# A change to a kernel

A Trainium2 kernel in raw Bass. Each change is traced through the code before it is run; then its result is given, and at the end why.

## The inputs

The reference program's inputs, by name, type and shape:

~~~text
x: float32 [6250, 128]
src: int32 [106250]
dst: int32 [106250]
edge_attr_32: float32 [106250, 32]
edge_weight: float32 [106250]
L0_gnn_w1: float32 [128, 128]
L0_gnn_b1: float32 [128]
L0_gnn_w2: float32 [128, 128]
L0_gnn_b2: float32 [128]
L1_gnn_weight: float32 [128, 128]
L1_gnn_att: float32 [1, 4, 64]
L1_gnn_bias: float32 [128]
L2_gnn_W1_w: float32 [128, 128]
L2_gnn_W1_b: float32 [128]
L3_gnn_Wq: float32 [128, 128]
L3_gnn_bq: float32 [128]
L3_gnn_Wk: float32 [128, 128]
L3_gnn_bk: float32 [128]
L3_gnn_Wv: float32 [128, 128]
L3_gnn_bv: float32 [128]
L3_gnn_We: float32 [32, 128]
L3_gnn_Wskip: float32 [128, 128]
L3_gnn_bskip: float32 [128]
~~~

## The kernel

This version passes the check below. Parts that the changes do not touch are left out, as marked.

~~~python
from contextlib import ExitStack
import numpy as np
import concourse.bass as bass
import concourse.mybir as mybir
F32 = mybir.dt.float32
BF16 = mybir.dt.bfloat16
I32 = mybir.dt.int32
ALU = mybir.AluOpType
ACT = mybir.ActivationFunctionType
AX_X = mybir.AxisListType.X
P = 128
N_NODES = 6250
N_EDGES = 106250
D = 128
HEADS = 4
HC = D // HEADS
EDGE_DIM = 32
CHUNK = P
GROUP = 8
CHUNKS = -(-N_EDGES // (CHUNK * GROUP)) * GROUP
GROUPS = CHUNKS // GROUP
E_PAD = CHUNKS * CHUNK
RING = 4
ROUNDS = GROUPS // RING
HALF = GROUP // 2
TILES = 52
N_PAD = TILES * P
# ... lines 28 to 31 left out
SUPERS = 8
ROWS = CHUNKS // SUPERS
SUPER_GROUPS = ROWS // GROUP
# ... lines 35 to 40 left out
    def sb(self, ctx, name, shape, dt=F32):
        return ctx.enter_context(self.nc.sbuf_tensor(name, shape, dt))
    def ps(self, ctx, name, shape):
        return ctx.enter_context(self.nc.psum_tensor(name, shape, F32))
    def sem(self, name):
        return self.nc.alloc_semaphore(name)
def wide(ap, n):
    return ap.unsqueeze(2).to_broadcast([ap.shape[0], ap.shape[1], n])
def along(ap, k):
    return ap.unsqueeze(1).to_broadcast([ap.shape[0], k, ap.shape[1]])
def load_bases(eng, regs, base_row, first):
    eng.load(regs, base_row[0:1, bass.ds(first, GROUP)])
    return [eng.snap(r, min_val=0, max_val=N_NODES) for r in regs]
class Kept:
    def __init__(self, core, ctx):
        def sb(name, shape, dt=F32):
            return core.sb(ctx, name, shape, dt)
        self.ident = sb("ident", [P, P])
        self.iota = sb("iota", [P, P])
        self.iota_p = sb("iota_p", [P, 1])
        self.src = sb("src_index", [P, CHUNKS + RING * GROUP], I32)
        self.local = sb("local_dst", [P, CHUNKS + HALF])
        self.base_row = sb("base_row", [1, CHUNKS], I32)
# ... lines 64 to 76 left out
        self.local_rows = dram("local_rows", P, CHUNKS, BF16)
# ... lines 78 to 95 left out
def set_up(core, k, x, src_cols, dst_cols, base_row):
    nc = core.nc
    with ExitStack() as ctx:
        def sb(name, shape, dt=F32):
            return core.sb(ctx, name, shape, dt)
# ... lines 101 to 115 left out
        seen = sb("seen", [P, TILES])
# ... lines 117 to 124 left out
        step = core.sem("setup_vector_step")
# ... lines 126 to 135 left out
        half = CHUNKS // 2
# ... lines 137 to 148 left out
        def _(pool):
# ... lines 150 to 155 left out
            nc.gpsimd.affine_select(out=k.ident[:], in_=k.ident[:], compare_op=ALU.not_equal, fill=1.0,
                                    base=0, pattern=[[-1, P]], channel_multiplier=1).then_inc(made, 1)
# ... lines 158 to 223 left out
def sum_over_edges(core, k, name, table, width, acc, kinds):
    nc = core.nc
    with ExitStack() as ctx:
        rows = core.sb(ctx, f"{name}_rows", [P, RING, GROUP, width])
        index = core.sb(ctx, f"{name}_index", [P, RING, GROUP], I32)
        hot = core.sb(ctx, f"{name}_hot", [P, 2, HALF, P])
        sums = [core.ps(ctx, f"{name}_sums{h}", [P, kinds, HALF, P]) for h in range(2)]
# ... lines 231 to 233 left out
        hot_ready = core.sem(f"{name}_hot_ready")
        summed = core.sem(f"{name}_summed")
        added = core.sem(f"{name}_added")
        FREE, EMPTY = 2 * RING, 2 * HALF
# ... lines 238 to 257 left out
        def _(pe):
            pe.sem_inc(summed, FREE)
            with pe.Fori(0, ROUNDS) as i:
                for r in range(RING):
                    pe.wait_ge(landing[r], i * 16 * GROUP + 16 * GROUP)
                    for h in range(2):
                        pe.wait_ge(hot_ready, i * 2 * RING + (2 * r + h + 1))
                        pe.wait_ge(added, i * 2 * RING * HALF + ((2 * r + h) * HALF + HALF))
                        for c in range(HALF):
                            row = rows[:, r, HALF * h + c, :]
# ... lines 268 to 275 left out
        def _(dve):
            base = [dve.alloc_register(f"{name}_base{c}") for c in range(GROUP)]
            def make_hot(first, h):
                nc.vector.tensor_tensor(hot[:, h, :, :], wide(k.local[:, bass.ds(first, HALF)], P),
                                        along(k.iota[:], HALF), ALU.is_equal).then_inc(hot_ready, 1)
            nc.vector.memset(acc, 0.0).then_inc(added, EMPTY)
            make_hot(0, 0)
            with dve.Fori(0, ROUNDS) as i:
                for r in range(RING):
                    first_node = load_bases(dve, base, k.base_row, i * RING * GROUP + r * GROUP)
                    for h in range(2):
# ... lines 287 to 290 left out
                        for c in range(HALF):
                            dve.wait_ge(added, i * 2 * RING * HALF + (EMPTY + n * HALF + c))
                            at = first_node[HALF * h + c]
                            window = acc[:, :, bass.ds(at, P)]
# ... lines 295 to 299 left out
        self.sem, self.steps = core.sem(name), steps
# ... lines 301 to 308 left out
def propagate_nodes(core, k, acc, table):
    nc = core.nc
    with ExitStack() as ctx:
        features = core.sb(ctx, "hop_features", [P, QUAD * P])
        weighted = core.sb(ctx, "hop_weighted", [P, QUAD, D])
# ... lines 314 to 338 left out
        def _(dve):
# ... lines 340 to 345 left out
            with dve.Fori(0, QUADS) as i:
# ... lines 347 to 353 left out
                nc.vector.tensor_tensor(scaled, scaled, weighted[:], ALU.add).then_inc(mixed.sem, 1)
                mixed.wait(dve, i, 3)
        @block.sync
        def _(sp):
            with sp.Fori(0, QUADS) as i:
                mixed.wait(sp, i, 3)
                sp.dma_start(rows_of(table, i), k.scaled[:, bass.ds(i * QUAD, QUAD), :]).then_inc(stored, 16)
            sp.wait_ge(stored, 16 * QUADS)
class Norm:
# ... lines 363 to 370 left out
    def vector(self, dve, i, vector, v, scalar, s):
# ... lines 372 to 377 left out
        dve.sem_inc(self.held, 1)
# ... lines 379 to 388 left out
    def scalar(self, act, i, vector, v, scalar):
        vector.wait(act, i, v + 2)
        self.nc.scalar.activation(self.deviation[:], self.mean_var[:, :, 1], ACT.Sqrt,
                                  bias=self.eps[:]).then_inc(scalar.sem, 1)
def leave_l0(core, k, ins, acc, x_out, table, dst_table):
    nc = core.nc
    WT = D + 2 * HEADS
    with ExitStack() as ctx:
        def sb(name, shape, dt=F32):
            return core.sb(ctx, f"l0_{name}", shape, dt)
# ... lines 399 to 427 left out
        def _(sp):
# ... lines 429 to 433 left out
            sp.dma_start(att[:].rearrange("p h s c -> p (h s c)"),
                         ins["L1_gnn_att"].rearrange("a h c -> a (h c)").to_broadcast([P, 2 * D])).then_inc(loaded, 16)
            stored.start(sp)
            with sp.Fori(0, QUADS) as i:
# ... lines 438 to 441 left out
                sp.dma_start(rows_of(dst_table, i), h[:, :, D + HEADS:WT]).then_inc(stored.sem, 16)
            stored.wait_before(sp, QUADS, 48)
        @block.vector
        def _(dve):
# ... lines 446 to 448 left out
            nc.vector.tensor_scalar(half_dinv[:], k.dinv[:], 0.5, None, ALU.mult).then_inc(ready, 1)
            dve.wait_ge(loaded, 96)
            heads = w_heads[:, 0:D].rearrange("p (h c) -> p h c", h=HEADS)
            for s in range(2):
                nc.vector.tensor_tensor(product[:], heads, att[:, :, s, :], ALU.mult).then_inc(ready, 1)
                dve.wait_ge(ready, 4 + 2 * s)
                nc.vector.tensor_reduce(w_heads[:, D + HEADS * s:D + HEADS * (s + 1)], product[:], AX_X,
                                        ALU.add).then_inc(ready, 1)
# ... lines 457 to 459 left out
            nc.vector.tensor_tensor(b12[:], w_ps[0:1, D:2 * D], b2[:], ALU.add).then_inc(ready, 1)
# ... lines 461 to 463 left out
            with dve.Fori(0, QUADS) as i:
                tiles = bass.ds(i * QUAD, QUAD)
                T.wait(dve, i, 1)
                nc.vector.tensor_tensor(mix[:], nodes[:], k.scaled[:, tiles, :], ALU.add).then_inc(V.sem, 1)
                V.wait(dve, i, 1)
                nc.vector.tensor_tensor(mix[:], mix[:], wide(half_dinv[:, tiles], D), ALU.mult).then_inc(V.sem, 1)
                V.wait(dve, i, 2)
                nc.vector.scalar_tensor_tensor(out=mix[:], in0=k.x[:, tiles, :], scalar=0.5, in1=mix[:],
                                               op0=ALU.mult, op1=ALU.add).then_inc(V.sem, 1)
                T.wait(dve, i, 3)
                stored.wait_before(dve, i, 48)
                nc.vector.tensor_tensor(z[:], out_ps[:], k.x[:, tiles, :], ALU.add).then_inc(V.sem, 1)
# ... lines 476 to 508 left out
        def _(act):
            A.start(act)
            act.wait_ge(ready, READY)
            with act.Fori(0, QUADS) as i:
                T.wait_before(act, i, 1)
                nc.scalar.copy(features[:], acc[:, 0, bass.ds(i * (QUAD * P), QUAD * P)]).then_inc(A.sem, 1)
                T.wait(act, i, 2)
                nc.scalar.activation(relu_t[:].rearrange("p (t n) -> p t n", t=QUAD), turned_ps[:],
                                     ACT.Relu).then_inc(A.sem, 1)
# ... lines 518 to 524 left out
def mark_segments(core, k, dst_line):
    nc = core.nc
    with ExitStack() as ctx:
        def sb(name, shape, dt=F32):
            return core.sb(ctx, f"mark_{name}", shape, dt)
        names = [sb(n, [ROWS, SUPERS, P], I32) for n in ("before", "here", "after")]
        values = [sb(n, [ROWS, SUPERS, P]) for n in ("before_f", "here_f", "after_f")]
        local = sb("local", [ROWS, SUPERS, P], BF16)
        row_keeps = sb("row_keeps", [ROWS, 2, SUPERS])
        level_ps = core.ps(ctx, "mark_level", [HEADS, 2, SUPERS, P])
        loaded, step, turned, stored = (core.sem(f"mark_{n}") for n in ("loaded", "step", "turned", "stored"))
# ... lines 536 to 538 left out
        def _(sp):
            for n in range(3):
                sp.dma_start(names[n][:], dst_line[n:n + E_PAD].rearrange("(s p e) -> p s e", s=SUPERS, p=ROWS)
                             ).then_inc(loaded, 16)
            sp.wait_ge(step, 4)
            sp.dma_start(k.local_rows.rearrange("(s p) e -> p s e", p=ROWS), local[:]).then_inc(stored, 16)
            sp.wait_ge(stored, 16)
        @block.vector
        def _(dve):
            dve.wait_ge(loaded, 48)
            for n in range(3):
                nc.vector.tensor_copy(values[n][:], names[n][:]).then_inc(step, 1)
            dve.wait_ge(step, 3)
            before, here, after = (v[:] for v in values)
            first = values[1][:, :, 0:1].to_broadcast([ROWS, SUPERS, P])
            nc.vector.tensor_tensor(local[:], here, first, ALU.subtract).then_inc(step, 1)
            nc.vector.tensor_tensor(k.goes_on[:], here, before, ALU.is_equal).then_inc(step, 1)
            nc.vector.tensor_tensor(k.stays[:], here, after, ALU.is_equal).then_inc(step, 1)
            nc.vector.tensor_tensor(k.ends[:], here, after, ALU.not_equal).then_inc(step, 1)
            dve.wait_ge(step, 7)
            nc.vector.tensor_scalar(k.reset[:], k.goes_on[:], -1.0, BIG, ALU.add, ALU.mult).then_inc(step, 1)
            nc.vector.tensor_reduce(row_keeps[:, 0, :], k.goes_on[:], AX_X, ALU.min).then_inc(step, 1)
            nc.vector.tensor_reduce(row_keeps[:, 1, :], k.stays[:], AX_X, ALU.min).then_inc(step, 1)
            nc.vector.memset(k.heads_on[:], 1.0).then_inc(step, 1)
            dve.wait_ge(turned, 1)
            nc.vector.tensor_copy(k.row_goes_on[:], level_ps[:, 0, :, 0:ROWS]).then_inc(step, 1)
            nc.vector.tensor_copy(k.row_stays[:], level_ps[:, 1, :, 0:ROWS]).then_inc(step, 1)
            dve.wait_ge(step, 13)
            nc.vector.tensor_scalar(k.row_reset[:], k.row_goes_on[:], -1.0, BIG, ALU.add, ALU.mult
                                    ).then_inc(step, 1)
        @block.gpsimd
        def _(pool):
            pool.wait_ge(step, 11)
            nc.gpsimd.affine_select(out=k.heads_on[:], in_=k.heads_on[:], compare_op=ALU.is_ge, fill=0.0,
                                    base=0, pattern=[[1, D]], channel_multiplier=-HC).then_inc(heads_cut, 1)
            pool.wait_ge(heads_cut, 1)
            nc.gpsimd.affine_select(out=k.heads_on[:], in_=k.heads_on[:], compare_op=ALU.is_ge, fill=0.0,
                                    base=HC - 1, pattern=[[-1, D]], channel_multiplier=HC).then_inc(heads_cut, 1)
        @block.tensor
        def _(pe):
            pe.wait_ge(step, 10)
            for kind in range(2):
                for s in range(SUPERS):
                    keeps = row_keeps[:, kind, s:s + 1].to_broadcast([ROWS, HEADS])
                    mm = nc.tensor.transpose(level_ps[:, kind, s, 0:ROWS], keeps, k.ident[0:ROWS, 0:ROWS])
            mm.then_inc(turned, 1)
class SegmentSoftmax:
# ... lines 586 to 588 left out
    def __init__(self, core, k, ctx, name, scale):
        def sb(n, shape, dt=F32):
            return core.sb(ctx, f"{name}_{n}", shape, dt)
        self.nc, self.k, self.scale = core.nc, k, scale
        self.logits = sb("logits", [P, ROWS, HEADS])
# ... lines 594 to 626 left out
    def vector(self, dve, s):
        nc, k, V, T, A = self.nc, self.k, self.V, self.T, self.A
        reset, goes_on, ends, row_reset, row_goes_on = (
            m[:, bass.ds(s, 1), :].rearrange("p a e -> p (a e)")
            for m in (k.reset, k.goes_on, k.ends, k.row_reset, k.row_goes_on))
        def scans(out, keep, x, initial, op0, op1, back=False):
            for h in range(HEADS):
# ... lines 634 to 636 left out
                first = initial if isinstance(initial, float) else initial[:, h:h + 1]
                last = nc.vector.tensor_tensor_scan(out=o, data0=a, data1=b, initial=first, op0=op0, op1=op1)
            last.then_inc(V.sem, 1)
        def both_ways(x, level, level_back, keep, row_keep, empty, op0, op1, v, t):
# ... lines 641 to 650 left out
            nc.vector.tensor_tensor(self.at_end[:], self.run[:], along(ends, HEADS), ALU.mult).then_inc(V.sem, 1)
            V.wait(dve, s, v + 5)
            scans(self.whole, stays, self.at_end, 0.0, ALU.mult, ALU.add, back=True)
# ... lines 654 to 656 left out
            nc.vector.tensor_tensor_scan(out=level_back[:, 0:ROWS][:, ::-1], data0=row_stays[:, ::-1],
                                         data1=self.level_ps[:, ::-1], initial=level_back[:, ROWS:],
                                         op0=ALU.mult, op1=ALU.add).then_inc(V.sem, 1)
# ... lines 660 to 662 left out
            scans(self.whole, stays, self.at_end, self.carried, ALU.mult, ALU.add, back=True)
        nc.vector.tensor_copy(self.stays[:], k.stays[:, bass.ds(s, 1), :].rearrange("p a e -> p (a e)")
                              ).then_inc(self.copied, 1)
        nc.vector.tensor_copy(self.row_stays[:], k.row_stays[:, bass.ds(s, 1), :].rearrange("p a e -> p (a e)")
# ... lines 667 to 671 left out
        both_ways(self.lg, self.row_max, self.row_max_back, reset, row_reset, -BIG, ALU.add, ALU.max, 1, 1)
# ... lines 673 to 678 left out
        nc.vector.tensor_tensor(self.row_sum[:, 0:1], self.row_sum[:, ROWS:], self.factor[:],
                                ALU.mult).then_inc(V.sem, 1)
        both_ways(self.lg, self.row_sum, self.row_sum_back, goes_on, row_goes_on, 0.0, ALU.mult, ALU.add, 15, 5)
# ... lines 682 to 689 left out
        nc.vector.tensor_tensor(self.lg[:], self.lg[:], self.whole[:], ALU.mult).then_inc(V.sem, 1)
        nc.vector.tensor_tensor(self.factor[:], self.factor[:], self.row_sum[:, 0:1], ALU.mult
# ... lines 692 to 696 left out
    def tensor(self, pe, s):
        nc, k, V, T, A = self.nc, self.k, self.V, self.T, self.A
        V.wait_before(pe, s, self.VECTOR_STEPS)
        for h in range(HEADS):
            mm = nc.tensor.transpose(self.rows_ps[:, h, :], self.logits[:, :, h], k.ident[:])
        mm.then_inc(T.sem, 1)
        def both_ways(level, level_back, v):
# ... lines 704 to 706 left out
            pe.sem_inc(self.held, 1)
# ... lines 708 to 711 left out
            pe.sem_inc(self.held, 1)
            nc.tensor.transpose(self.back_ps, level_back[:, 1:ROWS + 1], k.ident[0:HEADS, 0:HEADS]
                                ).then_inc(T.sem, 1)
        both_ways(self.row_max, self.row_max_back, 1)
        both_ways(self.row_sum, self.row_sum_back, 15)
        V.wait(pe, s, 31)
        nc.tensor.matmul(self.rescale_ps, k.heads_on[:], self.factor[:], start=True, stop=True)
        for h in range(HEADS):
            mm = nc.tensor.transpose(self.weights_ps[:, h, :], self.lg[:, h, :], k.ident[0:ROWS, 0:ROWS])
        mm.then_inc(T.sem, 1)
    def scalar(self, act, s):
        nc, V, T, A = self.nc, self.V, self.T, self.A
        T.wait(act, s, 1)
        nc.scalar.activation(self.lg[:], self.rows_ps, ACT.Copy, scale=self.scale).then_inc(A.sem, 1)
        V.wait(act, s, 13)
        nc.scalar.activation(self.factor[:], self.shift[:], ACT.Exp).then_inc(A.sem, 1)
        V.wait(act, s, 14)
        nc.scalar.activation(self.lg[:], self.lg[:], ACT.Exp).then_inc(A.sem, 1)
def attend(core, k, name, table, width, dst_table, dst_width, acc, scale, edge_attr_t=None, w_edge=None):
    nc = core.nc
    edges = edge_attr_t is not None
    LOOK = 4 if edges else 2
    with ExitStack() as ctx:
        def sb(n, shape, dt=F32):
            return core.sb(ctx, f"{name}_{n}", shape, dt)
        softmax = SegmentSoftmax(core, k, ctx, name, scale)
# ... lines 738 to 752 stand in the diff
        edge_ps = [core.ps(ctx, f"{name}_edge{h}", [P, HALF, D]) for h in range(2)] if edges else None
        staged = core.sem(f"{name}_staged")
# ... lines 755 to 775 stand in the diff
                superchunk(s, True, True)
            superchunk(SUPERS, False, True)
        @block.gpsimd
        def _(pool):
            def gather(i):
                for r in range(RING):
                    pool.wait_ge(staged, i * RING + (r + 1))
                    pool.sem_inc(taken, 1)
                    for c in range(GROUP):
                        nc.gpsimd.indirect_dma_start(
                            out=rows[:, r, c, :], out_offset=None, in_=table,
                            in_offset=bass.IndirectOffsetOnAxis(ap=index[:, r * GROUP + c:r * GROUP + c + 1],
                                                                axis=0)).then_inc(landing[r], 16)
                    if r > 0:
                        pool.wait_ge(landing[r - 1], i * 16 * GROUP + 16 * GROUP)
                        pool.sem_inc(landed, 1)
                    elif not isinstance(i, int):
                        pool.wait_ge(landing[RING - 1], i * 16 * GROUP)
                        pool.sem_inc(landed, 1)
            gather(0)
            with pool.Fori(1, ROUNDS) as i:
                gather(i)
            pool.wait_ge(landing[RING - 1], ROUNDS * 16 * GROUP)
            pool.sem_inc(landed, 1)
        @block.sync
        def _(sp):
# ... lines 802 to 820 stand in the diff
            def stage(group, slot):
                nc.scalar.copy(index[:, bass.ds(slot * GROUP, GROUP)], k.src[:, bass.ds(group * GROUP, GROUP)]
# ... lines 823 to 890 stand in the diff
            over_supers(pe, superchunk)
# ... lines 892 to 957 stand in the diff
                    node = dve.snap(base[0], min_val=0, max_val=N_NODES)
                    if summing:
                        dve.wait_ge(added, s * ROWS + EMPTY)
                    else:
                        dve.wait_ge(added, EMPTY)
                    column = acc[:, 0, bass.ds(node, 1)]
                    nc.vector.tensor_scalar(column, column, softmax.rescale[:], None, ALU.mult
                                            ).then_inc(rescaled, 1)
                    dve.wait_ge(rescaled, s + 1)
            over_supers(dve, superchunk)
            dve.wait_ge(added, EMPTY + CHUNKS)
def leave_l1(core, k, ins, acc, x_in, x_out, table):
    nc = core.nc
    with ExitStack() as ctx:
        def sb(name, shape, dt=F32):
            return core.sb(ctx, f"l1n_{name}", shape, dt)
        bias = sb("bias", [P, D])
        features = sb("features", [P, QUAD * P])
        x = sb("x", [P, QUAD, D])
        z = sb("z", [P, QUAD, D])
        weighted = sb("weighted", [P, QUAD, D + 1])
        norm = Norm(core, ctx, "l1n", z)
        nodes = core.ps(ctx, "l1n_nodes", [P, QUAD, D])
# ... lines 981 to 989 left out
        def _(sp):
            sp.dma_start(bias[:], ins["L1_gnn_bias"].rearrange("(a f) -> a f", a=1).to_broadcast([P, D])
# ... lines 992 to 994 left out
            def store(i):
                V.wait(sp, i, 8)
                sp.dma_start(rows_of(x_out, i), z[:]).then_inc(stored.sem, 16)
                sp.dma_start(rows_of(table, i), weighted[:]).then_inc(stored.sem, 16)
            with sp.Fori(1, QUADS) as i:
# ... lines 1000 to 1005 left out
        def _(dve):
# ... lines 1007 to 1009 left out
            with dve.Fori(0, QUADS) as i:
                inverse = wide(k.deg_inv[:, bass.ds(i * QUAD, QUAD)], D)
# ... lines 1012 to 1014 left out
                nc.vector.tensor_tensor(z[:], nodes[:], x[:], ALU.add).then_inc(V.sem, 1)
                V.wait(dve, i, 1)
                nc.vector.tensor_tensor(z[:], z[:], along(bias[:], QUAD), ALU.add).then_inc(V.sem, 1)
                norm.vector(dve, i, V, 2, A, 2)
                V.wait(dve, i, 6)
                nc.vector.tensor_tensor(weighted[:, :, 0:D], z[:], inverse, ALU.mult).then_inc(V.sem, 1)
                nc.vector.tensor_copy(weighted[:, :, D:D + 1], wide(k.deg_inv[:, bass.ds(i * QUAD, QUAD)], 1)
                                      ).then_inc(V.sem, 1)
        @block.tensor
        def _(pe):
            T.start(pe)
            with pe.Fori(0, QUADS) as i:
# ... lines 1027 to 1032 left out
        def _(act):
            A.start(act)
            act.wait_ge(ready, 1)
            with act.Fori(0, QUADS) as i:
                T.wait_before(act, i, 1)
                nc.scalar.copy(features[:], acc[:, 0, bass.ds(i * (QUAD * P), QUAD * P)]).then_inc(A.sem, 1)
                norm.scalar(act, i, V, 2, A)
def leave_l2(core, k, ins, acc, x_in, table, dst_table, x_skip):
    nc = core.nc
    with ExitStack() as ctx:
        def sb(name, shape, dt=F32):
            return core.sb(ctx, f"l2_{name}", shape, dt)
        w3t = sb("w3t", [P, D])
        bias = sb("bias", [P, D])
# ... lines 1047 to 1073 left out
        def _(sp):
            sp.dma_start(w3t[:], ins["w3_t"]).then_inc(loaded, 16)
            sp.dma_start(bias[:], ins["L2_gnn_W1_b"].rearrange("(a f) -> a f", a=1).to_broadcast([P, D])
# ... lines 1077 to 1083 left out
            def store(i):
# ... lines 1085 to 1088 left out
                sp.dma_start(rows_of(dst_table, i), heads[:, :, 2 * D:3 * D]).then_inc(stored.sem, 16)
                sp.dma_start(rows_of(x_skip[:, D:2 * D], i), heads[:, :, 3 * D:]).then_inc(stored.sem, 16)
            with sp.Fori(1, QUADS) as i:
# ... lines 1092 to 1097 left out
        def _(dve):
# ... lines 1099 to 1102 left out
            with dve.Fori(0, QUADS) as i:
                T.wait(dve, i, 1)
                dve.wait_ge(x_loaded, i * 16 + 16)
                nc.vector.tensor_tensor(cross[:], nodes[:], x[:], ALU.mult).then_inc(V.sem, 1)
                nc.vector.tensor_copy(n_sum[:], n_ps[:, 0:QUAD]).then_inc(V.sem, 1)
                stored.wait_before(dve, i, 64)
                nc.vector.tensor_tensor(z[:], x[:], along(bias[:], QUAD), ALU.add).then_inc(V.sem, 1)
                V.wait(dve, i, 3)
                nc.vector.tensor_tensor(z[:], z[:], wide(n_sum[:], D), ALU.mult).then_inc(V.sem, 1)
                V.wait(dve, i, 4)
                T.wait(dve, i, 3)
                nc.vector.tensor_tensor(z[:], z[:], out_ps[:], ALU.add).then_inc(V.sem, 1)
                V.wait(dve, i, 5)
                nc.vector.tensor_tensor(z[:], z[:], wide(k.deg_inv[:, bass.ds(i * QUAD, QUAD)], D), ALU.mult
                                        ).then_inc(V.sem, 1)
                V.wait(dve, i, 6)
                nc.vector.scalar_tensor_tensor(out=z[:], in0=z[:], scalar=0.01, in1=z[:], op0=ALU.mult,
                                               op1=ALU.max).then_inc(V.sem, 1)
                V.wait(dve, i, 7)
                nc.vector.tensor_tensor(z[:], z[:], x[:], ALU.add).then_inc(V.sem, 1)
                norm.vector(dve, i, V, 8, A, 4)
        @block.tensor
        def _(pe):
# ... lines 1126 to 1128 left out
            with pe.Fori(0, QUADS) as i:
# ... lines 1130 to 1155 left out
        def _(act):
            A.start(act)
            act.wait_ge(ready, 1)
            with act.Fori(0, QUADS) as i:
                T.wait_before(act, i, 1)
                nc.scalar.copy(features[:], acc[:, 0, bass.ds(i * (QUAD * P), QUAD * P)]).then_inc(A.sem, 1)
                nc.scalar.copy(counts[:], acc[0:1, 1, bass.ds(i * (QUAD * P), QUAD * P)]).then_inc(A.sem, 1)
# ... lines 1163 to 1170 left out
def leave_l3(core, k, acc, x_skip, out):
    nc = core.nc
    with ExitStack() as ctx:
        def sb(name, shape, dt=F32):
            return core.sb(ctx, f"l3n_{name}", shape, dt)
# ... lines 1176 to 1200 left out
        def _(dve):
            V.start(dve)
            nc.vector.memset(norm.eps[:], EPS).then_inc(ready, 1)
            with dve.Fori(0, QUADS) as i:
# ... lines 1205 to 1207 left out
                nc.vector.tensor_tensor(z[:], nodes[:], x[:, :, D:2 * D], ALU.add).then_inc(V.sem, 1)
                V.wait(dve, i, 1)
                nc.vector.scalar_tensor_tensor(out=z[:], in0=z[:], scalar=0.0, in1=x[:, :, 0:D], op0=ALU.max,
                                               op1=ALU.add).then_inc(V.sem, 1)
# ... lines 1212 to 1222 left out
        def _(act):
            A.start(act)
            act.wait_ge(ready, 1)
            with act.Fori(0, QUADS) as i:
                T.wait_before(act, i, 1)
                nc.scalar.copy(features[:], acc[:, 0, bass.ds(i * (QUAD * P), QUAD * P)]).then_inc(A.sem, 1)
                norm.scalar(act, i, V, 2, A)
def build(nc, ins, out):
    core = Core(nc)
    with ExitStack() as ctx:
        k = Kept(core, ctx)
        with ExitStack() as l0:
            k.x = core.sb(l0, "x_nodes", [P, TILES, D])
            k.scaled = core.sb(l0, "x_scaled", [P, TILES, D])
            acc = core.sb(l0, "l0_acc", [P, 1, N_PAD])
# ... lines 1238 to 1244 left out
        with ExitStack() as l1:
            acc = core.sb(l1, "l1_acc", [P, 1, N_PAD])
            attend(core, k, "l1", k.table1, D + HEADS, k.dst1, HEADS, acc[:], 1.0)
            leave_l1(core, k, ins, acc, k.x1, k.x2, k.table2)
        with ExitStack() as l2:
            acc = core.sb(l2, "l2_acc", [P, 2, N_PAD])
            sum_over_edges(core, k, "l2", k.table2, D + 1, acc[:], 2)
            leave_l2(core, k, ins, acc, k.x2, k.table3, k.dst3, k.x_skip)
        with ExitStack() as l3:
            acc = core.sb(l3, "l3_acc", [P, 1, N_PAD])
# ... lines 1255 to 1283 left out
~~~

## The check

Each version is built for the chip and then run in the instruction-level simulator with its race detector on. The run must end, and the outputs must be finite and agree with the reference within bounds. A version can fail by a data race, a semaphore race, a deadlock, NaN or inf, wrong values, a read of memory that it has not written, or a refusal by the build. The simulator fills memory that was never written with NaN and refuses most reads of bytes that still belong to an earlier tile. The race detector takes semaphore waits and drains, with what follows from them, as order. Queue order serves between TensorE's matmuls and transposes, except in the row-tile case below; on another engine it does not order a compute instruction's write after an earlier compute instruction's read, whatever the distance. It also counts as data races, when nothing orders them, two engines on one PSUM bank and 32-partition quadrant, reads included; two matmuls from different row tiles of one tiling mode into one bank and quadrant; and two Pool instructions in which different Q7 cores both read or both write the same 16 partitions, the cores being counted from each operand's start partition. A wait on an engine's compute instruction covers its earlier compute instructions. Most reads of SBUF or PSUM bytes last written under another tensor's name are refused, padding included.

## Change 1, to the kernel above

~~~diff
--- before.py
+++ after.py
@@ -738,15 +738,14 @@
         rows = sb("rows", [P, RING, GROUP, width])
         kept = sb("kept", [P, ROWS, D])
         index = sb("index", [P, RING * GROUP], I32)
-        target = sb("target", [P, 2 * HALF, dst_width])
-        local_all = sb("local_all", [P, 2, HALF * P], BF16)
-        distance = sb("distance", [P, 2, HALF * P])
-        pick = sb("pick", [P, 2, HALF, P])
+        target = sb("target", [P, 2, 2, HALF, dst_width])
+        local_all = sb("local_all", [P, 2, 2, HALF * P], BF16)
+        distance = sb("distance", [P, HALF * P])
+        pick = sb("pick", [P, 2, 2, HALF, P])
         hot = sb("hot", [P, 2, HALF, P])
         message = sb("message", [P, 2, HALF, D])
-        minus_p = sb("minus_p", [P, 1])
         key = sb("key", [P, 2, HALF, D if edges else HEADS])
-        attr = sb("attr", [EDGE_DIM, 2, HALF * P]) if edges else None
+        attr = sb("attr", [EDGE_DIM, 2, 2, HALF * P]) if edges else None
         we = sb("we", [EDGE_DIM, D]) if edges else None
         sums = [core.ps(ctx, f"{name}_sums{h}", [P, 1, HALF, P]) for h in range(2)]
         seen = [core.ps(ctx, f"{name}_seen{h}", [P, HALF, D]) for h in range(2)]
@@ -755,21 +754,31 @@
         taken = core.sem(f"{name}_taken")
         landing = [core.sem(f"{name}_landing{r}") for r in range(RING)]
         landed = core.sem(f"{name}_landed")
-        windows = [core.sem(f"{name}_windows{h}") for h in range(2)]
-        constant = core.sem(f"{name}_constant")
+        windows = [[core.sem(f"{name}_windows{w}{h}") for h in range(2)] for w in range(2)]
         we_loaded = core.sem(f"{name}_we_loaded")
         distance_ready = core.sem(f"{name}_distance")
         picked = core.sem(f"{name}_pick")
         values_kept = core.sem(f"{name}_values_kept")
         looked = core.sem(f"{name}_looked")
         logit = core.sem(f"{name}_logit_steps")
-        prepared = core.sem(f"{name}_prepared")
+        weighted = core.sem(f"{name}_weighted")
+        spread = core.sem(f"{name}_hot_distance")
+        hot_ready = core.sem(f"{name}_hot_ready")
         summed = core.sem(f"{name}_summed")
         added = core.sem(f"{name}_added")
         rescaled = core.sem(f"{name}_rescaled")
         EMPTY = 2 * HALF
         DMAS = HALF + (2 if edges else 1)
+        PAIRS = (SUPER_GROUPS - 1) // 2
         block = ctx.enter_context(nc.Block())
+        def over_groups(eng, s, group):
+            def at(g, w, n):
+                G = eng.snap(s * SUPER_GROUPS + g, min_val=0, max_val=GROUPS + SUPER_GROUPS - 1)
+                group(G, g, w, n)
+            at(0, 1, s * (PAIRS + 1))
+            with eng.Fori(0, PAIRS) as pair:
+                at(pair * 2 + 1, 0, s * PAIRS + pair)
+                at(pair * 2 + 2, 1, s * (PAIRS + 1) + (pair + 1))
         def over_supers(eng, superchunk):
             superchunk(0, True, False)
             with eng.Fori(1, SUPERS) as s:
@@ -802,19 +811,22 @@
             base = [sp.alloc_register(f"{name}_sp_base{c}") for c in range(GROUP)]
             if edges:
                 sp.dma_start(we[:], w_edge).then_inc(we_loaded, 16)
-            with sp.Fori(0, GROUPS) as i:
-                first_node = load_bases(sp, base, k.base_row, i * GROUP)
+            def load_windows(G, g, w, n):
+                first_node = load_bases(sp, base, k.base_row, G * GROUP)
                 for h in range(2):
-                    sp.wait_ge(looked, i * 2 + (h + 1))
-                    local = k.local_rows[bass.ds(i * GROUP + HALF * h, HALF), :]
-                    sp.dma_start(local_all[:, h, :], local.rearrange("(a c) e -> a (c e)", a=1)
-                                 .to_broadcast([P, HALF * P])).then_inc(windows[h], 16)
+                    sp.wait_ge(looked, G * 2 + (h + 3 if isinstance(g, int) else h + 1))
+                    local = k.local_rows[bass.ds(G * GROUP + HALF * h, HALF), :]
+                    sp.dma_start(local_all[:, w, h, :], local.rearrange("(a c) e -> a (c e)", a=1)
+                                 .to_broadcast([P, HALF * P])).then_inc(windows[w][h], 16)
                     if edges:
-                        sp.dma_start(attr[:, h, :], edge_attr_t[:, bass.ds(i * (GROUP * P) + HALF * h * P, HALF * P)]
-                                     ).then_inc(windows[h], 16)
+                        sp.dma_start(attr[:, w, h, :],
+                                     edge_attr_t[:, bass.ds(G * (GROUP * P) + HALF * h * P, HALF * P)]
+                                     ).then_inc(windows[w][h], 16)
                     for c in range(HALF):
-                        sp.dma_start(target[:, HALF * h + c, :],
-                                     dst_table[bass.ds(first_node[HALF * h + c], P), :]).then_inc(windows[h], 16)
+                        sp.dma_start(target[:, w, h, c, :],
+                                     dst_table[bass.ds(first_node[HALF * h + c], P), :]).then_inc(windows[w][h], 16)
+            with sp.Fori(0, SUPERS) as s:
+                over_groups(sp, s, load_windows)
         @block.scalar
         def _(act):
             act.sem_inc(values_kept, 1)
@@ -823,68 +835,87 @@
                                ).then_inc(staged, 1)
             for g in range(RING - 1):
                 stage(g, g)
-            act.wait_ge(constant, 1)
+            def make_pick(G, w, n, h):
+                act.wait_ge(windows[w][h], n * (16 * DMAS) + 16 * DMAS)
+                act.wait_ge(picked, G * 2 + (h + 1))
+                nc.scalar.activation(distance[:], local_all[:, w, h, :], ACT.Abs, bias=k.iota_p[:], scale=-1.0
+                                     ).then_inc(distance_ready, 1)
+                act.wait_ge(distance_ready, G * 2 + (h + 1))
+                nc.scalar.activation(pick[:, w, h, :, :].rearrange("p c e -> p (c e)"), distance[:],
+                                     ACT.Relu, bias=1.0, scale=-1.0).then_inc(picked, 1)
+            def make_hot(B, h):
+                act.wait_ge(summed, B * 2 + (h + 1))
+                for c in range(HALF):
+                    mark = nc.scalar.activation(hot[:, h, c, :], k.iota[:], ACT.Abs, scale=-1.0,
+                                                bias=k.local[:, bass.ds(B * GROUP + (HALF * h + c), 1)])
+                mark.then_inc(spread, 1)
+                act.wait_ge(spread, B * 2 + (h + 1))
+                half = hot[:, h, :, :].rearrange("p c n -> p (c n)")
+                nc.scalar.activation(half, half, ACT.Relu, bias=1.0, scale=-1.0).then_inc(hot_ready, 1)
             def superchunk(s, gathered, summing):
-                if not gathered:
-                    return
-                with act.Fori(0, SUPER_GROUPS) as g:
-                    G = act.snap(s * SUPER_GROUPS + g, min_val=0, max_val=GROUPS - 1)
-                    act.wait_ge(logit, G * (2 * LOOK) + 2 * LOOK)
-                    if not edges:
-                        act.wait_ge(values_kept, G + 1)
-                    stage(G + (RING - 1), act.snap((G + (RING - 1)) & (RING - 1), min_val=0, max_val=RING - 1))
-                    for h in range(2):
-                        act.wait_ge(windows[h], G * (16 * DMAS) + 16 * DMAS)
-                        act.wait_ge(looked, G * 2 + (h + 1))
-                        nc.scalar.activation(distance[:, h, :], local_all[:, h, :], ACT.Abs, bias=minus_p[:]
-                                             ).then_inc(distance_ready, 1)
-                        act.wait_ge(distance_ready, G * 2 + (h + 1))
-                        nc.scalar.activation(pick[:, h, :, :].rearrange("p c e -> p (c e)"), distance[:, h, :],
-                                             ACT.Relu, bias=1.0, scale=-1.0).then_inc(picked, 1)
-                    if not edges:
+                def group(G, g, w, n):
+                    if gathered:
+                        for h in range(2):
+                            act.wait_ge(looked, G * 2 + (h + 3 if isinstance(g, int) else h + 1))
+                            make_pick(G, w, n, h)
+                        act.wait_ge(logit, G * (2 * LOOK) + 2 * LOOK)
+                        if not edges:
+                            act.wait_ge(values_kept, G + 1)
+                        stage(G + (RING - 1), act.snap((G + (RING - 1)) & (RING - 1), min_val=0, max_val=RING - 1))
+                    if summing:
+                        B = act.snap(G - SUPER_GROUPS, min_val=0, max_val=GROUPS - 1)
+                        for h in range(2):
+                            make_hot(B, h)
+                    if gathered and not edges:
                         act.wait_ge(landed, G + 1)
                         slot = act.snap(G & (RING - 1), min_val=0, max_val=RING - 1)
                         if summing:
-                            act.wait_ge(prepared, (G - SUPER_GROUPS) * 4 + 4)
+                            act.wait_ge(weighted, B * 2 + 2)
                         nc.scalar.copy(kept[:, bass.ds(g * GROUP, GROUP), :],
                                        rows[:, bass.ds(slot, 1), :, 0:D].rearrange("p a c f -> p (a c) f")
                                        ).then_inc(values_kept, 1)
-                softmax.scalar(act, s)
+                over_groups(act, s, group)
+                if gathered:
+                    softmax.scalar(act, s)
+            act.sem_inc(picked, 1)
             softmax.A.start(act)
             over_supers(act, superchunk)
         @block.tensor
         def _(pe):
-            pe.sem_inc(looked, 2)
+            pe.sem_inc(looked, 4)
             pe.sem_inc(summed, 2)
             softmax.T.start(pe)
             if edges:
                 pe.wait_ge(we_loaded, 16)
-            def look(G, h):
-                pe.wait_ge(windows[h], G * (16 * DMAS) + 16 * DMAS)
-                pe.wait_ge(picked, G * 2 + (h + 1))
+            def look(G, w, n, h):
+                pe.wait_ge(windows[w][h], n * (16 * DMAS) + 16 * DMAS)
+                pe.wait_ge(picked, G * 2 + (h + 2))
                 pe.wait_ge(logit, G * (2 * LOOK) + (h + 1) * LOOK)
                 for c in range(HALF):
-                    mm = nc.tensor.matmul(seen[h][:, c, 0:dst_width], pick[:, h, c, :],
-                                          target[:, HALF * h + c, :], start=True, stop=True)
+                    mm = nc.tensor.matmul(seen[h][:, c, 0:dst_width], pick[:, w, h, c, :],
+                                          target[:, w, h, c, :], start=True, stop=True)
                     if edges:
-                        mm = nc.tensor.matmul(edge_ps[h][:, c, :], attr[:, h, c * P:(c + 1) * P], we[:],
+                        mm = nc.tensor.matmul(edge_ps[h][:, c, :], attr[:, w, h, c * P:(c + 1) * P], we[:],
                                               start=True, stop=True)
                 mm.then_inc(looked, 1)
-            def sum_up(G, h):
-                pe.wait_ge(prepared, G * 4 + (2 * h + 2))
-                pe.wait_ge(added, G * (2 * HALF) + (HALF * h + HALF))
+            def sum_up(B, h):
+                pe.wait_ge(hot_ready, B * 2 + (h + 1))
+                pe.wait_ge(weighted, B * 2 + (h + 1))
+                pe.wait_ge(added, B * (2 * HALF) + (HALF * h + HALF))
                 for c in range(HALF):
                     mm = nc.tensor.matmul(sums[h][:, 0, c, :], message[:, h, c, :], hot[:, h, c, :],
                                           start=True, stop=True)
                 mm.then_inc(summed, 1)
             def superchunk(s, gathered, summing):
-                with pe.Fori(0, SUPER_GROUPS) as g:
-                    G = pe.snap(s * SUPER_GROUPS + g, min_val=0, max_val=GROUPS + SUPER_GROUPS - 1)
-                    for h in range(2):
-                        if gathered:
-                            look(G, h)
-                        if summing:
-                            sum_up(G - SUPER_GROUPS, h)
+                def group(G, g, w, n):
+                    if gathered:
+                        for h in range(2):
+                            look(G, w, n, h)
+                    if summing:
+                        B = pe.snap(G - SUPER_GROUPS, min_val=0, max_val=GROUPS - 1)
+                        for h in range(2):
+                            sum_up(B, h)
+                over_groups(pe, s, group)
                 if gathered:
                     pe.wait_ge(logit, s * (SUPER_GROUPS * 2 * LOOK) + (SUPER_GROUPS * 2 + 2) * LOOK)
                     softmax.tensor(pe, s)
@@ -892,66 +923,84 @@
         @block.vector
         def _(dve):
             base = [dve.alloc_register(f"{name}_base{c}") for c in range(GROUP)]
-            nc.vector.tensor_scalar(minus_p[:], k.iota_p[:], -1.0, None, ALU.mult).then_inc(constant, 1)
             nc.vector.memset(acc, 0.0).then_inc(added, EMPTY)
             dve.sem_inc(logit, 2 * LOOK)
             softmax.start_vector(dve)
-            def prepare(G, g, h):
-                dve.wait_ge(summed, G * 2 + (h + 1))
-                nc.vector.tensor_tensor(hot[:, h, :, :], wide(k.local[:, bass.ds(G * GROUP + HALF * h, HALF)], P),
-                                        along(k.iota[:], HALF), ALU.is_equal).then_inc(prepared, 1)
+            def weigh(B, g, h):
+                dve.wait_ge(summed, B * 2 + (h + 1))
                 weight = softmax.weights[:, :, bass.ds(g * GROUP + HALF * h, HALF)].rearrange("p h j -> p j h")
                 nc.vector.tensor_tensor(message[:, h, :, :].rearrange("p j (h c) -> p j h c", h=HEADS),
                                         kept[:, bass.ds(g * GROUP + HALF * h, HALF), :]
                                         .rearrange("p j (h c) -> p j h c", h=HEADS),
                                         weight.unsqueeze(3).to_broadcast([P, HALF, HEADS, HC]),
-                                        ALU.mult).then_inc(prepared, 1)
-            def look(G, g, h, slot, summing):
-                dve.wait_ge(looked, G * 2 + (h + 3))
+                                        ALU.mult).then_inc(weighted, 1)
+            def look(G, g, h, slot, summing, step):
                 row = rows[:, bass.ds(slot, 1), HALF * h:HALF * (h + 1), :].rearrange("p a c f -> p (a c) f")
                 logits = softmax.logits[:, bass.ds(g * GROUP + HALF * h, HALF), :]
                 done = G * (2 * LOOK) + (2 + h) * LOOK
+                if step == 1:
+                    if h == 0:
+                        dve.wait_ge(landed, G + 1)
+                    dve.wait_ge(looked, G * 2 + (h + 5))
                 if not edges:
-                    nc.vector.tensor_tensor(key[:, h, :, :], row[:, :, D:D + HEADS], seen[h][:, :, 0:HEADS],
-                                            ALU.add).then_inc(logit, 1)
+                    if step == 1:
+                        nc.vector.tensor_tensor(key[:, h, :, :], row[:, :, D:D + HEADS], seen[h][:, :, 0:HEADS],
+                                                ALU.add).then_inc(logit, 1)
+                    else:
+                        dve.wait_ge(logit, done + 1)
+                        nc.vector.scalar_tensor_tensor(out=logits, in0=key[:, h, :, :], scalar=0.2,
+                                                       in1=key[:, h, :, :], op0=ALU.mult, op1=ALU.max
+                                                       ).then_inc(logit, 1)
+                elif step == 1:
+                    nc.vector.tensor_tensor(key[:, h, :, :], row[:, :, 0:D], edge_ps[h][:], ALU.add
+                                            ).then_inc(logit, 1)
+                elif step == 2:
+                    if summing:
+                        dve.wait_ge(weighted, (G - SUPER_GROUPS) * 2 + (h + 1))
+                    nc.vector.tensor_tensor(kept[:, bass.ds(g * GROUP + HALF * h, HALF), :], row[:, :, D:2 * D],
+                                            edge_ps[h][:], ALU.add).then_inc(logit, 1)
+                elif step == 3:
                     dve.wait_ge(logit, done + 1)
-                    nc.vector.scalar_tensor_tensor(out=logits, in0=key[:, h, :, :], scalar=0.2,
-                                                   in1=key[:, h, :, :], op0=ALU.mult, op1=ALU.max
-                                                   ).then_inc(logit, 1)
-                    return
-                nc.vector.tensor_tensor(key[:, h, :, :], row[:, :, 0:D], edge_ps[h][:], ALU.add).then_inc(logit, 1)
-                if summing:
-                    dve.wait_ge(prepared, (G - SUPER_GROUPS) * 4 + (2 * h + 2))
-                nc.vector.tensor_tensor(kept[:, bass.ds(g * GROUP + HALF * h, HALF), :], row[:, :, D:2 * D],
-                                        edge_ps[h][:], ALU.add).then_inc(logit, 1)
-                dve.wait_ge(logit, done + 1)
-                nc.vector.tensor_tensor(key[:, h, :, :], key[:, h, :, :], seen[h][:], ALU.mult).then_inc(logit, 1)
-                dve.wait_ge(logit, done + 3)
-                nc.vector.tensor_reduce(logits, key[:, h, :, :].rearrange("p j (h c) -> p j h c", h=HEADS), AX_X,
-                                        ALU.add).then_inc(logit, 1)
-            def add(G, h, first_node):
-                dve.wait_ge(summed, G * 2 + (h + 3))
-                for c in range(HALF):
-                    dve.wait_ge(added, G * (2 * HALF) + (EMPTY + HALF * h + c))
-                    window = acc[:, :, bass.ds(first_node[HALF * h + c], P)]
-                    nc.vector.tensor_tensor(window, window, sums[h][:, :, c, :], ALU.add).then_inc(added, 1)
+                    nc.vector.tensor_tensor(key[:, h, :, :], key[:, h, :, :], seen[h][:], ALU.mult
+                                            ).then_inc(logit, 1)
+                else:
+                    dve.wait_ge(logit, done + 3)
+                    nc.vector.tensor_reduce(logits, key[:, h, :, :].rearrange("p j (h c) -> p j h c", h=HEADS),
+                                            AX_X, ALU.add).then_inc(logit, 1)
+            def add(B, h, c, first_node):
+                if c == 0:
+                    dve.wait_ge(summed, B * 2 + (h + 3))
+                dve.wait_ge(added, B * (2 * HALF) + (EMPTY + HALF * h + c))
+                window = acc[:, :, bass.ds(first_node[HALF * h + c], P)]
+                nc.vector.tensor_tensor(window, window, sums[h][:, :, c, :], ALU.add).then_inc(added, 1)
             def superchunk(s, gathered, summing):
-                with dve.Fori(0, SUPER_GROUPS) as g:
-                    G = dve.snap(s * SUPER_GROUPS + g, min_val=0, max_val=GROUPS + SUPER_GROUPS - 1)
+                def group(G, g, w, n):
                     if gathered:
                         slot = dve.snap(G & (RING - 1), min_val=0, max_val=RING - 1)
-                    if summing:
-                        B = dve.snap(G - SUPER_GROUPS, min_val=0, max_val=GROUPS - 1)
-                        first_node = load_bases(dve, base, k.base_row, B * GROUP)
-                    for h in range(2):
-                        if summing:
-                            prepare(B, g, h)
-                        if gathered:
-                            if h == 0:
-                                dve.wait_ge(landed, G + 1)
-                            look(G, g, h, slot, summing)
-                        if summing:
-                            add(B, h, first_node)
+                        look_step = lambda h, step: look(G, g, h, slot, summing, step)
+                    else:
+                        look_step = lambda h, step: None
+                    if not summing:
+                        for h in range(2):
+                            for step in range(1, LOOK + 1):
+                                look_step(h, step)
+                        return
+                    B = dve.snap(G - SUPER_GROUPS, min_val=0, max_val=GROUPS - 1)
+                    weigh(B, g, 0)
+                    look_step(0, 1)
+                    weigh(B, g, 1)
+                    look_step(0, 2)
+                    first_node = load_bases(dve, base, k.base_row, B * GROUP)
+                    if edges:
+                        look_step(0, 3)
+                        between = [(0, 4), (1, 1), (1, 2), (1, 3), (1, 4)]
+                    else:
+                        between = [(1, 1), (1, 2)]
+                    for n in range(GROUP):
+                        add(B, n // HALF, n % HALF, first_node)
+                        if n < len(between):
+                            look_step(*between[n])
+                over_groups(dve, s, group)
                 if gathered:
                     softmax.vector(dve, s)
                     dve.load([base[0]], k.base_row[0:1, bass.ds(s * ROWS, 1)])
~~~

### Trace

1. Hunks, in order.
 - Tensors: `target`, `local_all`, `pick` and `attr` gain a window index `w`. `distance` shrinks to one half. `minus_p` goes.
 - Semaphores: `windows` becomes four. `constant` and `prepared` go. `weighted`, `spread` and `hot_ready` come.
 - `over_groups` replaces the flat group loop.
 - Sync: loads go to `[w, h]`.
 - Scalar: picks move ahead of the staging, and `hot` moves here from Vector.
 - Tensor: `looked` starts at 4, and both looks precede both sums.
 - Vector: `prepare` becomes `weigh`, `look` is cut into steps, and `add` takes one chunk.

2. Constants. CHUNKS = 832, GROUPS = 104, ROWS = 104, SUPER_GROUPS = 13, PAIRS = 6. Group 0 uses w=1; pair p covers g=2p+1 (w=0) and 2p+2 (w=1), ending at 12. Window 1 has `n` = 0..6 in s=0 and starts at 7 in s=1; window 0 has 0..5, then starts at 6. These equal the earlier load counts of each window. Last: G=103 is g=12, w=1, n=55, the 56th load (8×7).

3. Can Sync overwrite a window in use? Look (G,h) leaves `looked` at 2G+h+5. For g≥2 the last user is G-2, leaving 2G+h+1, the value awaited. For g=1 the last user is g=11 of the superchunk before, G-3, so the same wait suffices. For g=0 it is g=12, G-1, leaving 2G+h+3, the value chosen by `isinstance(g, int)`. G=0 needs 3 and 4, G=1 needs 3 and 4, and the initial 4 meets all. G=13 needs 29 and 30, which look(12,h) gives. The matmul waits on `picked`, so `looked` also covers Scalar's read of `local_all`. Closed.

4. Can DMA counts mix on `windows[w][h]`? The next load into that pair starts after `looked`, and that look waited for the full count and for Scalar's pick. Only one window's DMAs are in flight per semaphore, and readers await all 16*DMAS, as the Trainium skill's DMA page asks. Closed.

5. Single `distance`. `picked` starts at 1; pick (G,h) waits 2G+h+1 and leaves 2G+h+2. At G=0,h=1 the wait is 2, so the first Relu has finished reading before the next Abs writes. `distance_ready` 2G+h+1 orders Abs before Relu. Tensor's `picked, G * 2 + (h + 2)` is the exact result. `pick[w,h]` is protected by step 3's values. The new expression is |p - local|, equal to the old |local - p|, and `iota_p` belongs to `Kept`, so removing `constant` leaves no unwritten bias.

6. `hot` on Scalar. `summed` starts at 2; `make_hot(B,h)` waits 2B+h+1, which is sum_up(B-1,h). Four Abs instructions write different columns, and the last increments `spread`; the wait covers the earlier three under the check's rule. Relu then works in place and raises `hot_ready` to 2B+h+1, Tensor's value. relu(1-|local-iota|) on integer values equals `is_equal`. The bias is a [P,1] column of `k.local`, at most column 831, with partition count 128. The Scalar page allows a per-partition pointer bias. Its start is register-held, which no other printed bias is; the Trainium skill does not forbid or confirm that form for a scalar pointer. This remains a residual doubt about the build.

7. `message` and `kept`. `weighted` runs 2B+h+1, and Tensor waits exactly that. `weigh` waits for the previous sum from that half. On the edge layer step 2 waits `weighted` (G-13)*2+h+1 before overwriting `kept`; on the other layer Scalar waits B*2+2 before its copy. `weights` is separated from its writer by `rescaled >= s+1`, since a wait covers earlier Vector instructions. Closed.

8. Do the split look steps keep `logit` numbering? With summing and edges the order is (0,1),(0,2),(0,3),(0,4),(1,1)..(1,4), with other work between but no other `logit` increments. From 8, G=0 makes 9..16. h=0 has done=8, step 3 waits 9, step 4 waits 11. h=1 has done=12 and waits 13 and 15. Without edges the order is (0,1),(0,2),(1,1),(1,2). Step 1 rewrites `key` after `looked` 2G+h+5; Tensor's look first waited for the previous reduce of that half, so this write after a read is ordered through Tensor. Closed.

9. PSUM. Tensor writes `seen` and `edge_ps` only after all steps of G-1 for that half. It writes `sums[h]` after `added` 8B+4h+4, where the adds of B-1 for that half are complete. Vector's first add waits `summed` 2B+h+3. Each of these tensors fills one 2 KiB bank per half, so no new two-engine overlap appears.

10. Could the new order cycle? At G=13, B=0: Scalar picks from loaded windows, waits for the logits of G=12, stages group 16, then makes hot. Tensor looks at both halves, needing the windows, the picks and, of the logits, only those of G=12, before summing. Vector weighs, looks at half 0, and waits for sum_up(0,0) before its first add; that sum needs hot, weight and earlier adds, all available. Half 1's look sits among the adds, but Tensor's look(13,1) already ran, and no sum of B needs it. Scalar's logit wait in G=14 needs those steps complete, and their hot was made in G=13. Group G's `landed` needs G+1 staged, done at Scalar's G-2. The final superchunk has only hot, weigh, sum and add; Scalar now visits it and skips softmax. No cycle.

11. Ring reuse. Staging G+3 waits logits through G-1, and without edges `values_kept` G+1, so the slot's rows and index are free. Real last staging is group 106, ending at column 856 of 864.

12. Static ranges: `at` snaps G with maximum 116, now used to index `base_row`, `local_rows`, `src` and `edge_attr_t`. Real values there stop at 103. Whether the builder judges the declared maximum is not printed, nor what `snap` does with the plain integer of `superchunk(0, ...)`. These are doubts, not findings.

13. Space on the edge layer: target +4, local_all +2, distance -2, pick +4, attr +4, about +12 KiB. Printed tensors of this layer come near the usable size: acc 26 KiB, kept 52, rows 32, window and message tensors about 43, plus `Kept` and softmax. Exact shapes of the latter two are left out, so the total cannot be formed. A refusal for space is possible.

14. Weighing. No printed access, count or wait fails. The riskiest access is the DMA into window 1 at a superchunk's start, closed by `h + 3 if isinstance(g, int)`. The remaining risk is a build refusal, from space, the declared maximum of G, or the dynamic bias. The forecast is that it passes.

Verdict before the run: it passes the check (chance of passing: 64 in 100).

### Result

The version passed the check.

## Why change 1 passed

A near version failed with a data race:

~~~text
PsumBankConflict: PSUM bank conflict (core 0): PE WRITE(l3_seen0) and the earlier DVE READ(l3_seen0) both use PSUM bank 4, partitions 0-31, and nothing orders them: the earlier instruction is DVE instruction #6084 and engine PE is only synchronized with DVE instructions through #6083.
Prior Instruction I-8315 : DVE TensorTensor wait:S[l3_logit_steps]>=9 out=[dt.float32@l3_key_set:[[1024, 128], [1, 512]]] in=[dt.float32@l3_key_set:[[1024, 128], [1, 512]], dt.float32@l3_seen0_set:[[512, 128], [1, 512]]] op=AluOpType.mult  update:S[l3_logit_steps]++1
[cut]
~~~

From that version to this one:

~~~diff
--- before.py
+++ after.py
@@ -982,7 +982,7 @@
                         look_step = lambda h, step: None
                     if not summing:
-                        for step in range(1, LOOK + 1):
-                            look_step(0, step)
-                            look_step(1, step)
+                        for h in range(2):
+                            for step in range(1, LOOK + 1):
+                                look_step(h, step)
                         return
                     B = dve.snap(G - SUPER_GROUPS, min_val=0, max_val=GROUPS - 1)
~~~

One counter, `logit`, guards both halves of `seen` and `edge_ps`. Tensor's `pe.wait_ge(logit, G * (2 * LOOK) + (h + 1) * LOOK)` counts increments without naming a half, so it protects half 0 only if half 0's steps that read `seen` or `edge_ps` are all among the increments counted.

The passing non-summing branch keeps that with `for h in range(2):` outside `for step in range(1, LOOK + 1):`. With LOOK = 4 and a start of 8, group 0 raises 9 to 12 on half 0 and 13 to 16 on half 1. Tensor's look at G=1, h=0 waits for 12, the half 0 reduce.

The near version put the step outside. Steps (0,1), (1,1), (0,2), (1,2) then reach 12 before (0,3), the multiply that reads `seen[0]`. The message shows this: a multiply waiting `l3_logit_steps` >= 9 and reading `l3_seen0`, with PE synchronized only one Vector instruction short of it. Likely that is step 3 of group 0.

In the kernel before the change, `look` ran one half to its end. The summing branch also keeps every half 0 step ahead of half 1. The deciding rule is the check's: two engines on one PSUM bank and quadrant must be ordered. The PSUM page says the same of bank × quadrant.

On a chip. No chip run of this version is shown, and a pass in the simulator leaves that open.

The trace in hindsight. Steps 8 and 9 decided it: 9..16 for group 0, and Tensor rewriting `seen` only after a half's own steps. Step 8 walked the summing order and did not quote the non-summing loops that the near version altered.

Step 13 does not bear out "Printed tensors of this layer come near the usable size": its four figures, 26, 52, 32 and 43 KiB, add to 153, about 55 below 208, and the rest it names, `Kept` and softmax, could not be totalled.

Step 7 on `weights` rested on left-out lines. The pass settles the doubts about the register-held bias, the declared maximum of 116 and space as far as the build goes.

To carry over. When a consumer's wait counts increments of one semaphore shared by two buffers, recount which buffer each increment belongs to in every branch that reorders the producer's steps.
